# Rescheduling the next batch's layernorm work (statistics, aggregation, normalised features) to earlier, spread-out slots, and shortening GpSimd's mask look-ahead

A Trainium2 kernel in raw Bass, reviewed for correctness before it was run.

## The reference

~~~python
import numpy as np
import jax
import jax.numpy as jnp
def _softmax(x, axis=-1):
    return jax.nn.softmax(x, axis=axis)
def _gelu(x):
    return jax.nn.gelu(x, approximate=True)
def _silu(x):
    return jax.nn.silu(x)
def _sigmoid(x):
    return jax.nn.sigmoid(x)
def _layernorm(x, axis=-1, eps=1e-05):
    m = jnp.mean(x, axis=axis, keepdims=True)
    v = jnp.var(x, axis=axis, keepdims=True)
    return (x - m) / jnp.sqrt(v + eps)
def _scatter_add(tgt, idx, src, axis=0):
    return tgt.at[idx].add(src)
def _segment_sum(src, seg, n):
    return jax.ops.segment_sum(src, seg, n)
kernel_name = 'mk_adj_preln_d1_adj_r2_a41190'
def setup_inputs(seed: int=0):
    np.random.seed(seed)
    _w = jnp.asarray
    def _rec_inputs():
        import jax
        import jax.numpy as jnp
        _gk = jax.random.key(seed)
        x = -0.0005146 + 1 * jax.random.normal(jax.random.fold_in(_gk, 1), (8, 1024, 128), jnp.float32)
        _a = jax.random.bernoulli(jax.random.fold_in(_gk, 2), 0.015625, (8, 1024, 1024))
        adj = _a.astype(jnp.int32)
        return (x, adj)
    x, adj = _rec_inputs()
    def _L0_gnn_setup():
        import jax, jax.numpy as jnp
        import numpy as np
        B, N, C, OUT, S = (4, 1024, 128, 128, 25)
        DENSITY = 0.008
        key = jax.random.key(seed)
        kA, kX, kW = jax.random.split(key, 3)
        A = jax.random.bernoulli(kA, DENSITY, (B, N, N)).astype(jnp.int32)
        X = jax.random.normal(kX, (B, N, C), dtype=jnp.float32)
        W = jax.random.normal(kW, (2 * C, OUT), dtype=jnp.float32) * np.float32(1.0 / np.sqrt(2 * C))
        b = jnp.zeros((OUT,), dtype=jnp.float32)
        return {'A': A, 'X': X, 'W': W, 'b': b}
    _L0_gnn_all = _L0_gnn_setup()
    _L0_gnn_in = {k: v for k, v in _L0_gnn_all.items() if k in ('W', 'b')}
    del _L0_gnn_all
    return {'x': x, 'adj': adj, 'L0_gnn_W': _L0_gnn_in['W'], 'L0_gnn_b': _L0_gnn_in['b']}
def reference(x, adj, L0_gnn_W, L0_gnn_b):
    import jax
    import jax.numpy as jnp
    def _L0_gnn_ref(A, X, W, b):
        import jax, jax.numpy as jnp
        import numpy as np
        B, N, C, OUT, S = (4, 1024, 128, 128, 25)
        DENSITY = 0.008
        mask = A != 0
        neg_inf = jnp.float32(-jnp.inf)
        pri = -jnp.arange(N, dtype=jnp.float32)
        scores = jnp.where(mask, pri, neg_inf)
        vals, idx = jax.lax.top_k(scores, S)
        valid = vals > neg_inf
        feats = jax.vmap(lambda x, i: x[i])(X, idx)
        feats = jnp.where(valid[..., None], feats, neg_inf)
        agg = feats.max(axis=2)
        degree = mask.sum(axis=-1)
        agg = jnp.where((degree <= S)[..., None], jnp.maximum(agg, 0.0), agg)
        h = jnp.concatenate([X, agg], axis=-1)
        out = jax.nn.relu(jnp.einsum('bnf,fo->bno', h, W) + b)
        return out
    h = jnp.maximum(_layernorm(x, axis=-1), 0.0)
    x = x + _L0_gnn_ref(adj, h, L0_gnn_W, L0_gnn_b)
    return x
_drawn_inputs = setup_inputs
def setup_inputs(seed=0):
    import zlib
    import numpy as np
    out = dict(_drawn_inputs(seed))
    spreads = {'L0_gnn_b': (0.0, 0.1)}
    factors = {}
    for name, (base, spread) in spreads.items():
        noise = np.random.default_rng([zlib.crc32(name.encode()), seed]).standard_normal(out[name].shape)
        drawn = base * np.exp(spread * noise) if base else spread * noise
        out[name] = jnp.asarray(drawn.astype(out[name].dtype))
    for name, factor in factors.items():
        out[name] = (out[name] * factor).astype(out[name].dtype)
    return out
~~~

## The kernel before

This version passed the check below.

~~~python
from contextlib import ExitStack
import concourse.bass as bass
from concourse import mybir
F32 = mybir.dt.float32
F16 = mybir.dt.float16
I32 = mybir.dt.int32
ALU = mybir.AluOpType
ACT = mybir.ActivationFunctionType
P = 128
LIMIT = 25
EPS = 1e-5
SCALE = 4096.0
STATIC = 8
EDGE = 1050
MARK = 512
CODE_AT = MARK // 2
PAIR = 13
SHARED = 2 * STATIC - PAIR
FROM_ACT = (4, 5, 10, 12)
AHEAD_ACT = 6
ORDINALS = STATIC + 32
EXTRA = PAIR - STATIC
LOOKAHEAD = 3
ONEHOTS = 8
VALIDS = 4
WIDTH = 512
def adj_preln_kernel(nc, x, xT, adjT, W, b, outT):
    B, N, C = x.shape
    K = N // P
    H = N // WIDTH
    PREP = H * K
    PAIRS = K // 2
    SLOTS = PAIRS * PAIR
    BY_ACT = len(FROM_ACT)
    ORDER_AT = {2 + p * (SLOTS - 10) // PREP: p for p in range(PREP)}
    RENUMBER_AT = {n + 1: p for n, p in ORDER_AT.items()}
    DENSE_AT = {1: 0, 4: 1}
    TRANSPOSE_AT = {PAIR * (1 + half) + 2: half for half in range(H)}
    MAKE_H_AT = 2 * SLOTS // 3
    assert len(ORDER_AT) == PREP and H == 2
    WORD_STEPS = 16
    WORD_MAX = 5 + 8 * 5 + 64 + (LIMIT - STATIC) * (128 + 4096)
    def parts(t):
        return [(c, s) for c, s in ((0, t), (1, PAIR + 1 - t)) if s <= STATIC]
    BY_DVE = [(t, q) for t in range(1, PAIR + 1) if t not in FROM_ACT for q in range(len(parts(t)))]
    assert PAIRS * len(BY_DVE) % ONEHOTS == 0
    def onehot_index(pair, t, q):
        return pair * len(BY_DVE) + BY_DVE.index((t, q))
    ctx = ExitStack()
    with ctx:
        def sb(name, shape, dt):
            return ctx.enter_context(nc.sbuf_tensor(name, shape, dt))
        def sem(name):
            return ctx.enter_context(nc.semaphore(name))
        adj_in = sb("adj_in", [P, K, N], I32)
        nonedge = sb("nonedge", [P, K, N], F16)
        valid = sb("valid", [P, VALIDS, WIDTH], F16)
        code = sb("code", [P, 2, K, N], F16)
        onehot = sb("onehot", [P, ONEHOTS, N], F16)
        tail_onehot = sb("tail_onehot", [P, N], F16)
        extra_onehot = sb("extra_onehot", [P, 2, N], F16)
        x_in = sb("x_in", [P, K, C], F32)
        stats = sb("stats", [P, K, 6], F32)
        mv = sb("mv", [P, K, 2], F32)
        var_eps = sb("var_eps", [P, K], F32)
        rstd = sb("rstd", [P, K], F32)
        rstd_s = sb("rstd_s", [P, K], F32)
        mean_neg = sb("mean_neg", [P, K], F32)
        shift = sb("shift", [P, K], F32)
        h32 = sb("h32", [P, K, C], F32)
        h16 = sb("h16", [P, 2, 2, K, C], F16)
        hT = sb("hT", [P, N], F32)
        agg = sb("agg", [P, 2, N], F32)
        act_onehot = sb("act_onehot", [P, BY_ACT, N], F16)
        distance = sb("distance", [P, N], F16)
        xT_in = sb("xT_in", [P, N], F32)
        act_out = sb("act_out", [P, N], F32)
        out_sb = sb("out_sb", [P, N], F32)
        over = sb("over", [P, 2], F32)
        over_sum = sb("over_sum", [P, 1], F32)
        tail_f = sb("tail_f", [1, K + PAIRS], F32)
        over_a, over_b, fits_a, fits_b, clash, clash_bit, flag, flag_bit = (
            sb(name, [1, PAIRS], F32)
            for name in ("over_a", "over_b", "fits_a", "fits_b", "clash", "clash_bit", "flag", "flag_bit"))
        pair_word = sb("pair_word", [1, PAIRS + 1], F32)
        over_junk = sb("over_junk", [P, WIDTH], F16)
        tail_word = sb("tail_word", [1, 2, PAIRS + 1], I32)
        w_in = sb("w_in", [P, 2, C], F32)
        w_sb = sb("w_sb", [P, 2, C], F32)
        b_sb = sb("b_sb", [P, 1], F32)
        count_here = sb("count_here", [P, P], F16)
        count_rest = sb("count_rest", [P, P], F16)
        number = sb("number", [P, P], F16)
        ident = sb("ident", [P, P], F16)
        pick_row = sb("pick_row", [P, K, P], F16)
        iota_i = sb("iota_i", [P, K], I32)
        iota_s = sb("iota_s", [P, ORDINALS], I32)
        iota_f = sb("iota_f", [P, K], F32)
        valid_bias = sb("valid_bias", [P, K], F32)
        code_bias = sb("code_bias", [P, 1], F32)
        over_bias = sb("over_bias", [P, 1], F32)
        slot_code = sb("slot_code", [P, ORDINALS], F32)
        act_target = sb("act_target", [P, ORDINALS], F32)
        minus_half = sb("minus_half", [P, K], F32)
        gathered = [ctx.enter_context(nc.psum_tensor(f"gathered{i}", [P, N], F32)) for i in range(2)]
        ordinal_ps = ctx.enter_context(nc.psum_tensor("ordinal_ps", [P, WIDTH], F32))
        number_ps = ctx.enter_context(nc.psum_tensor("number_ps", [P, WIDTH], F32))
        degree_ps = ctx.enter_context(nc.psum_tensor("degree_ps", [P, WIDTH], F32))
        dense_ps = ctx.enter_context(nc.psum_tensor("dense_ps", [P, WIDTH], F32))
        adj_loaded = [sem(f"adj_loaded{k}") for k in range(K)]
        x_loaded = sem("x_loaded")
        xT_loaded = sem("xT_loaded")
        w_loaded = sem("w_loaded")
        const_set = sem("const_set")
        const_ready = sem("const_ready")
        flag_bit_set = sem("flag_bit_set")
        bias_ready = sem("bias_ready")
        w_ready = sem("w_ready")
        nonedge_ready = sem("nonedge_ready")
        ordinal_ready = sem("ordinal_ready")
        valid_ready = sem("valid_ready")
        number_ready = sem("number_ready")
        code_ready = sem("code_ready")
        over_ready = sem("over_ready")
        over_summed = sem("over_summed")
        tail_row = sem("tail_row")
        tail_step = sem("tail_step")
        distance_ready = sem("distance_ready")
        act_onehot_ready = sem("act_onehot_ready")
        last_added = sem("last_added")
        last_stored = sem("last_stored")
        tail_loaded = sem("tail_loaded")
        onehot_ready = sem("onehot_ready")
        gather_ready = sem("gather_ready")
        max_done = sem("max_done")
        extra_ready = sem("extra_ready")
        tail_onehot_ready = sem("tail_onehot_ready")
        tail_gather_ready = sem("tail_gather_ready")
        tail_max_done = sem("tail_max_done")
        agg_done = sem("agg_done")
        stats_part = sem("stats_part")
        stats_ready = sem("stats_ready")
        pool_step = sem("pool_step")
        norm_ready = sem("norm_ready")
        h32_ready = sem("h32_ready")
        hi_ready = sem("hi_ready")
        lo_ready = sem("lo_ready")
        dense_ready = sem("dense_ready")
        dense_read = sem("dense_read")
        added = sem("added")
        stored = sem("stored")
        passed = {name: sem(f"{name}_passed") for name in ("pool", "dve", "pe", "act")}
        def hold(eng, name, semaphore, value):
            eng.wait_ge(semaphore, value)
            eng.sem_inc(passed[name], 1)
        class Word:
            def __init__(self, eng, par, pair):
                word = eng.value_load(tail_word[0:1, par, pair:pair + 1], min_val=0, max_val=WORD_MAX)
                self.extra = (word & 7, (word >> 3) & 7)
                self.clash = (word >> 6) & 1
                self.over = ((word >> 7) & 31, (word >> 12) & 31)
        def flags_of(eng, name, b, par):
            hold(eng, name, tail_loaded, b + 1)
            return eng.value_load(tail_word[0:1, par, PAIRS:PAIRS + 1], min_val=0, max_val=2 ** PAIRS - 1)
        def tail(eng, name, b, par, pair, word, done, tail_slot):
            n_next = PAIR * (pair + 1)
            (extra_a, extra_b), (over_a, over_b), c = word.extra, word.over, word.clash
            with eng.If(over_a + over_b + c - extra_a - extra_b > 0):
                with eng.If(over_a - extra_a > 0):
                    with eng.Fori(STATIC + 1 + extra_a, STATIC + 1 + over_a) as s:
                        tail_slot(b, par, 2 * pair, n_next, s, done)
                with eng.If(over_b + c - extra_b > 0):
                    with eng.Fori(STATIC + 1 + extra_b - c * SHARED, STATIC + 1 + over_b) as s:
                        tail_slot(b, par, 2 * pair + 1, n_next, s, done)
                eng.sem_inc(passed[name], 1)
        def ordinal_first(half):
            return (ordinal_ps, dense_ps)[half][:, :]
        def degree_first(half):
            return (degree_ps[0:K + PAIRS, :], gathered[0][0:K + PAIRS, 0:WIDTH])[half]
        def number_first(half):
            return (number_ps[:, :], gathered[0][:, WIDTH:])[half]
        block = ctx.enter_context(nc.Block())
        @block.sync
        def _(sp):
            def load(nb, first):
                if not first:
                    sp.wait_ge(hi_ready, nb)
                    sp.wait_ge(stats_ready, nb)
                sp.dma_start(x_in[:, :, :], x[nb].rearrange("(k p) c -> p k c", p=P)).then_inc(x_loaded, 16)
                for k in range(K):
                    if not first:
                        sp.wait_ge(nonedge_ready, K * (nb - 1) + k + 1)
                    sp.dma_start(adj_in[:, k, :], adjT[nb, k * P:(k + 1) * P, :]).then_inc(adj_loaded[k], 16)
            def load_xT(nb, first):
                if not first:
                    sp.wait_ge(added, nb + 1)
                sp.dma_start(xT_in[:, :], xT[nb]).then_inc(xT_loaded, 16)
            load(0, True)
            for part in range(2):
                sp.dma_start(w_in[:, part, :], W[part * C:(part + 1) * C, :]).then_inc(w_loaded, 16)
            sp.dma_start(b_sb[:, :], b.rearrange("(o u) -> o u", u=1)).then_inc(w_loaded, 16)
            load_xT(0, True)
            load(1, False)
            with sp.Fori(2, B) as nb:
                load(nb, False)
                load_xT(nb - 1, False)
            load_xT(B - 1, False)
            for half in range(H):
                cols = slice(half * WIDTH, (half + 1) * WIDTH)
                sp.wait_ge(last_added, half + 1)
                sp.dma_start(outT[B - 1, :, cols], out_sb[:, cols]).then_inc(last_stored, 16)
            sp.wait_ge(stored, 16 * (B - 1))
            sp.wait_ge(last_stored, 16 * H)
        @block.gpsimd
        def _(pool):
            pool.sem_inc(added, 1)
            n_set = 0
            for t, v in ((count_here, 1.0), (count_rest, 1.0), (number, 1.0), (ident, 0.0), (pick_row, 0.0),
                         (minus_half, -0.5), (over_bias, float(P - PAIR))):
                pool.memset(t[:, :] if len(t.shape) == 2 else t[:, :, :], v).then_inc(const_set, 1)
                n_set += 1
            pool.iota(iota_i[:, :], [[P, K]], base=0, channel_multiplier=1).then_inc(const_set, 1)
            pool.iota(iota_s[:, :], [[1, ORDINALS]], base=0, channel_multiplier=0).then_inc(const_set, 1)
            n_set += 2
            pool.wait_ge(const_set, n_set)
            for t, sign, base in ((count_here, 1, 0), (number, 1, 0), (count_rest, -1, -1)):
                pool.affine_select(out=t[:, :], in_=t[:, :], compare_op=ALU.is_ge, fill=0.0, base=base,
                                   pattern=[[sign, P]], channel_multiplier=-sign).then_inc(const_set, 1)
            pool.tensor_copy(iota_f[:, :], iota_i[:, :]).then_inc(const_set, 1)
            pool.tensor_copy(slot_code[:, :], iota_s[:, :]).then_inc(const_set, 1)
            n_set += 5
            pool.wait_ge(const_set, n_set)
            for t, diagonal in ((count_here, 1.0 - EDGE), (count_rest, float(EDGE)), (number, 1.0 + MARK),
                                (ident, 1.0)):
                pool.affine_select(out=t[:, :], in_=t[:, :], compare_op=ALU.not_equal, fill=diagonal, base=0,
                                   pattern=[[-1, P]], channel_multiplier=1).then_inc(const_ready, 1)
            for k in range(K):
                pool.memset(pick_row[:, k, k:k + 1], 1.0).then_inc(const_ready, 1)
                pool.memset(pick_row[:, k, K + k // 2:K + k // 2 + 1], 1.0).then_inc(const_ready, 1)
            pool.memset(over_bias[0:K, :], P / 2 - STATIC).then_inc(const_ready, 1)
            for pair in range(PAIRS):
                pool.memset(flag_bit[0:1, pair:pair + 1], 2.0 ** pair).then_inc(flag_bit_set, 1)
            pool.wait_ge(flag_bit_set, PAIRS)
            pool.tensor_scalar(valid_bias[:, :], iota_f[:, :], -1.0, LIMIT - 0.5, ALU.mult, ALU.add).then_inc(bias_ready, 1)
            pool.tensor_scalar(act_target[:, :], slot_code[:, :], -1.0, -float(CODE_AT), ALU.mult, ALU.add).then_inc(bias_ready, 1)
            pool.tensor_scalar(code_bias[:, :], iota_f[:, 0:1], 0.5, 0.5, ALU.mult, ALU.add).then_inc(bias_ready, 1)
            def nonedges(nb, ks):
                for k in ks:
                    hold(pool, "pool", adj_loaded[k], 16 * (nb + 1))
                    if not (isinstance(nb, int) and nb == 0):
                        hold(pool, "pool", ordinal_ready, PREP * (nb - 1) + min(PREP, (H - 1) * K + k + 2))
                    pool.tensor_scalar(nonedge[:, k, :], adj_in[:, k, :], 0.0, None, ALU.is_equal).then_inc(nonedge_ready, 1)
            def norm(nb):
                hold(pool, "pool", stats_ready, nb + 1)
                if not (isinstance(nb, int) and nb == 0):
                    hold(pool, "pool", h32_ready, nb)
                pool.tensor_scalar(var_eps[:, :], mv[:, :, 1], EPS, None, ALU.add).then_inc(pool_step, 1)
                pool.tensor_scalar(mean_neg[:, :], mv[:, :, 0], -1.0, None, ALU.mult).then_inc(pool_step, 1)
                hold(pool, "pool", pool_step, 4 * nb + 2)
                pool.tensor_tensor(rstd[:, :], var_eps[:, :], minus_half[:, :], ALU.pow).then_inc(pool_step, 1)
                hold(pool, "pool", pool_step, 4 * nb + 3)
                pool.tensor_scalar(rstd_s[:, :], rstd[:, :], SCALE, None, ALU.mult).then_inc(pool_step, 1)
                hold(pool, "pool", pool_step, 4 * nb + 4)
                pool.tensor_tensor(shift[:, :], mean_neg[:, :], rstd_s[:, :], ALU.mult).then_inc(norm_ready, 1)
            def low_part(nb, par):
                pool.wait_ge(hi_ready, nb + 1)
                pool.tensor_tensor(h16[:, par, 1, :, :], h32[:, :, :], h16[:, par, 0, :, :], ALU.subtract).then_inc(lo_ready, 1)
            def tail_counts(nb, par):
                ROWS = K + PAIRS
                pool.wait_ge(over_ready, H * (nb + 1))
                pool.tensor_tensor(over_sum[0:ROWS, :], over[0:ROWS, 0:1], over[0:ROWS, 1:2], ALU.add).then_inc(over_summed, 1)
                hold(pool, "pool", over_summed, nb + 1)
                pool.dma_start(tail_f[0:1, 0:ROWS], over_sum[0:ROWS, :]).then_inc(tail_row, 16)
                hold(pool, "pool", tail_row, 16 * (nb + 1))
                first, second = (tail_f[0:1, 0:K].rearrange("u (p c) -> u p c", c=2)[:, :, c] for c in range(2))
                clashes = tail_f[0:1, K:ROWS]
                step = [0]
                def small(op, *args):
                    op(*args).then_inc(tail_step, 1)
                    step[0] += 1
                def written():
                    hold(pool, "pool", tail_step, WORD_STEPS * nb + step[0])
                most = float(LIMIT - STATIC)
                small(pool.tensor_scalar, clash[:, :], clashes, 1.0, None, ALU.min)
                small(pool.tensor_scalar, over_a[:, :], first, most, 128.0, ALU.min, ALU.mult)
                small(pool.tensor_scalar, over_b[:, :], second, most, 4096.0, ALU.min, ALU.mult)
                small(pool.tensor_scalar, clash_bit[:, :], clashes, 1.0, 64.0, ALU.min, ALU.mult)
                small(pool.tensor_scalar, fits_a[:, :], first, float(EXTRA), None, ALU.min)
                small(pool.tensor_scalar, fits_b[:, :], second, float(EXTRA), 8.0, ALU.min, ALU.mult)
                written()
                small(pool.tensor_tensor, over_a[:, :], over_a[:, :], over_b[:, :], ALU.add)
                small(pool.tensor_scalar, clash[:, :], clash[:, :], -1.0, 1.0, ALU.mult, ALU.add)
                small(pool.tensor_tensor, fits_a[:, :], fits_a[:, :], fits_b[:, :], ALU.add)
                written()
                small(pool.tensor_tensor, over_a[:, :], over_a[:, :], clash_bit[:, :], ALU.add)
                small(pool.tensor_tensor, fits_a[:, :], fits_a[:, :], clash[:, :], ALU.mult)
                written()
                small(pool.tensor_scalar, flag[:, :], over_a[:, :], 1.0, None, ALU.min)
                small(pool.tensor_tensor, pair_word[0:1, 0:PAIRS], over_a[:, :], fits_a[:, :], ALU.add)
                written()
                small(pool.tensor_tensor, flag[:, :], flag[:, :], flag_bit[:, :], ALU.mult)
                written()
                small(pool.tensor_tensor, flag[:, 0:2], flag[:, 0:2], flag[:, 2:4], ALU.add)
                written()
                small(pool.tensor_tensor, pair_word[0:1, PAIRS:], flag[:, 0:1], flag[:, 1:2], ALU.add)
                written()
                assert step[0] == WORD_STEPS and PAIRS == 4
                pool.tensor_copy(tail_word[0:1, par, :], pair_word[0:1, :]).then_inc(tail_loaded, 1)
            def finish(b):
                pool.wait_ge(dense_read, 4 * b + 5)
                pool.wait_ge(xT_loaded, 16 * (b + 1))
                if not (isinstance(b, int) and b == 0):
                    pool.wait_ge(stored, 16 * b)
                pool.tensor_tensor(out_sb[:, :], act_out[:, :], xT_in[:, :], ALU.add).then_inc(added, 1)
                pool.wait_ge(added, b + 2)
                pool.dma_start(outT[b], out_sb[:, :]).then_inc(stored, 16)
            norm(0)
            low_part(0, 0)
            tail_counts(0, 0)
            nonedges(1, range(K // 2))
            with pool.Fori(1, B - 1) as nb:
                par = nb & 1
                nonedges(nb, range(K // 2, K))
                norm(nb)
                low_part(nb, par)
                nonedges(nb + 1, range(K // 2))
                tail_counts(nb, par)
                finish(nb - 1)
            nonedges(B - 1, range(K // 2, K))
            norm(B - 1)
            low_part(B - 1, (B - 1) & 1)
            tail_counts(B - 1, (B - 1) & 1)
            finish(B - 2)
        @block.scalar
        def _(act):
            act.sem_inc(dense_read, 1)
            act.wait_ge(bias_ready, 3)
            act.wait_ge(const_ready, 4 + 2 * K + 1)
            def edges(nb, p):
                half, k = divmod(p, K)
                act.wait_ge(ordinal_ready, PREP * nb + p + 1)
                if not (isinstance(nb, int) and nb == 0 and p < VALIDS):
                    act.wait_ge(number_ready, PREP * nb + p - VALIDS + 1)
                act.activation(valid[:, p % VALIDS, :], ordinal_ps[:, :], ACT.Sign,
                               bias=valid_bias[:, k:k + 1]).then_inc(valid_ready, 1)
            def codes(nb, par, p):
                half, k = divmod(p, K)
                act.wait_ge(number_ready, PREP * nb + p + 1)
                if p == 0 and not (isinstance(nb, int) and nb < 2):
                    act.wait_ge(agg_done, nb - 1)
                act.activation(code[:, par, k, half * WIDTH:(half + 1) * WIDTH], number_ps[:, :], ACT.Identity,
                               bias=code_bias[:, :], scale=0.5).then_inc(code_ready, 1)
                if k == K - 1:
                    count_over(nb, half, degree_ps[0:K + PAIRS, :])
            def count_over(nb, half, degrees):
                if not (isinstance(nb, int) and nb == 0):
                    act.wait_ge(over_summed, nb)
                if half:
                    act.wait_ge(over_ready, H * nb + half)
                act.activation(over_junk[0:K + PAIRS, :], degrees, ACT.Relu,
                               bias=over_bias[0:K + PAIRS, :], scale=0.5,
                               accum_out=over[0:K + PAIRS, half:half + 1]).then_inc(over_ready, 1)
            def edges_first(p):
                k, half = divmod(p, H)
                act.wait_ge(ordinal_ready, p + 1)
                if p >= VALIDS:
                    act.wait_ge(number_ready, p - VALIDS + 1)
                act.activation(valid[:, p % VALIDS, :], ordinal_first(half), ACT.Sign,
                               bias=valid_bias[:, k:k + 1]).then_inc(valid_ready, 1)
            def make_h(nb, par):
                act.wait_ge(x_loaded, 16 * (nb + 1))
                act.wait_ge(norm_ready, nb + 1)
                if not (isinstance(nb, int) and nb == 0):
                    act.wait_ge(lo_ready, nb)
                for k in range(K):
                    last = act.activation(h32[:, k, :], x_in[:, k, :], ACT.Relu, bias=shift[:, k:k + 1],
                                          scale=rstd_s[:, k:k + 1])
                last.then_inc(h32_ready, 1)
                act.wait_ge(h32_ready, nb + 1)
                act.activation(h16[:, par, 0, :, :], h32[:, :, :], ACT.Copy).then_inc(hi_ready, 1)
            def copy_hT(b, half):
                act.wait_ge(dense_ready, 4 * b + half + 1)
                act.activation(hT[:, half * WIDTH:(half + 1) * WIDTH], dense_ps[:, :], ACT.Copy).then_inc(dense_read, 1)
            def relu_out(b, half):
                act.wait_ge(dense_ready, 4 * b + 3 + half)
                if half == 0:
                    act.wait_ge(added, b + 1)
                act.activation(act_out[:, half * WIDTH:(half + 1) * WIDTH], dense_ps[:, :], ACT.Relu,
                               bias=b_sb[:, :]).then_inc(dense_read, 1)
            def make_onehot(b, par, j):
                pair, t = j // BY_ACT, FROM_ACT[j % BY_ACT]
                (c, ordinal), = parts(t)
                k = 2 * pair + c
                if not (isinstance(b, int) and b == 0 and pair == 0):
                    act.wait_ge(gather_ready, SLOTS * b + PAIR * (pair - 1) + t)
                hold(act, "act", act_onehot_ready, PAIRS * BY_ACT * b + j + 1)
                act.activation(distance[:, :], code[:, par, k, :], ACT.Abs,
                               bias=act_target[:, ordinal:ordinal + 1]).then_inc(distance_ready, 1)
                act.wait_ge(distance_ready, PAIRS * BY_ACT * b + j + 1)
                act.activation(act_onehot[:, j % BY_ACT, :], distance[:, :], ACT.Relu, bias=1.0,
                               scale=-1.0).then_inc(act_onehot_ready, 1)
            ACT_AT = {(j // BY_ACT) * PAIR + FROM_ACT[j % BY_ACT] - 1 - AHEAD_ACT: j for j in range(PAIRS * BY_ACT)}
            def body(b, par, par_next, first, last):
                for n in range(SLOTS):
                    if not last and n in ORDER_AT:
                        edges(b + 1, ORDER_AT[n])
                    if not last and n in RENUMBER_AT:
                        codes(b + 1, par_next, RENUMBER_AT[n])
                    if n in ACT_AT:
                        make_onehot(b, par, ACT_AT[n])
                    elif not last and n - SLOTS in ACT_AT:
                        make_onehot(b + 1, par_next, ACT_AT[n - SLOTS])
                    if not first and n in DENSE_AT:
                        relu_out(b - 1, DENSE_AT[n])
                    if n in TRANSPOSE_AT:
                        copy_hT(b, TRANSPOSE_AT[n])
                    if n == MAKE_H_AT and not last:
                        make_h(b + 1, par_next)
            for p in range(H):
                edges_first(p)
            make_h(0, 0)
            for p in range(H, PREP):
                edges_first(p)
            act.wait_ge(number_ready, PREP)
            for half in range(H):
                count_over(0, half, degree_first(half))
            act.sem_inc(act_onehot_ready, 1)
            for n in range(-AHEAD_ACT, 0):
                if n in ACT_AT:
                    make_onehot(0, 0, ACT_AT[n])
            act.wait_ge(w_loaded, 48)
            body(0, 0, 1, True, False)
            with act.Fori(1, B - 1) as b:
                body(b, b & 1, (b + 1) & 1, False, False)
            body(B - 1, (B - 1) & 1, 0, False, True)
            for half in range(H):
                relu_out(B - 1, half)
        @block.vector
        def _(dve):
            def stats_of(nb, k):
                if k == 0:
                    dve.wait_ge(x_loaded, 16 * (nb + 1))
                dve.bn_stats(stats[:, k, :], x_in[:, k, :]).then_inc(stats_part, 1)
            def means_of(nb, k):
                if k == 0:
                    hold(dve, "dve", stats_part, K * (nb + 1))
                    if not (isinstance(nb, int) and nb == 0):
                        hold(dve, "dve", norm_ready, nb)
                last = dve.bn_aggr(mv[:, k, :], stats[:, k, :])
                if k == K - 1:
                    last.then_inc(stats_ready, 1)
            def make_onehots(b, par, n):
                pair, t = n // PAIR, n % PAIR + 1
                if t in FROM_ACT:
                    return
                for q, (c, s) in enumerate(parts(t)):
                    k = 2 * pair + c
                    if s == (1 if c == 0 else STATIC):
                        dve.wait_ge(code_ready, H * (k + 1) if isinstance(b, int) and b == 0
                                    else PREP * b + (H - 1) * K + k + 1)
                    dve.tensor_scalar(onehot[:, onehot_index(pair, t, q) % ONEHOTS, :], code[:, par, k, :],
                                      float(CODE_AT + s), None, ALU.is_equal).then_inc(onehot_ready, 1)
            def take_max(b, par, n):
                dve.wait_ge(gather_ready, SLOTS * b + n + 1)
                if n == 0:
                    dve.tensor_scalar(agg[:, par, :], gathered[0][:, :], 0.0, None, ALU.max).then_inc(max_done, 1)
                else:
                    dve.wait_ge(max_done, SLOTS * b + n)
                    dve.tensor_tensor(agg[:, par, :], gathered[n % 2][:, :], agg[:, par, :], ALU.max).then_inc(max_done, 1)
            def tail_slot(b, par, k, n_next, s, done):
                dve.reg_add(done, done, 1)
                d = dve.snap(done)
                dve.tensor_scalar(tail_onehot[:, :], code[:, par, k, :], float(CODE_AT), slot_code[:, bass.ds(s, 1)],
                                  ALU.subtract, ALU.is_equal).then_inc(tail_onehot_ready, 1)
                dve.wait_ge(tail_gather_ready, d)
                dve.wait_ge(max_done, SLOTS * b + n_next)
                dve.tensor_tensor(agg[:, par, :], gathered[n_next % 2][:, :], agg[:, par, :], ALU.max).then_inc(tail_max_done, 1)
                hold(dve, "dve", tail_max_done, d)
            def make_extra(par, pair, t, extras):
                c, s = (1, PAIR + 1 - t) if t <= EXTRA else (0, t)
                dve.reg_add(extras, extras, 1)
                dve.tensor_scalar(extra_onehot[:, t % 2, :], code[:, par, 2 * pair + c, :], float(CODE_AT + s), None,
                                  ALU.is_equal).then_inc(extra_ready, 1)
            def body(b, par, par_next, last, done, extras):
                def step(n):
                    ahead = n + LOOKAHEAD
                    if ahead < SLOTS:
                        make_onehots(b, par, ahead)
                    elif not last:
                        make_onehots(b + 1, par_next, ahead - SLOTS)
                    take_max(b, par, n)
                    if not last and 2 * K <= n < 3 * K:
                        stats_of(b + 1, n - 2 * K)
                    if not last and 3 * K <= n < 4 * K:
                        means_of(b + 1, n - 3 * K)
                flags = flags_of(dve, "dve", b, par)
                for pair in range(PAIRS):
                    def steps(first, last_t):
                        for t in range(first, last_t + 1):
                            step(PAIR * pair + t - 1)
                    def extra(t):
                        make_extra(par, pair, t, extras)
                    with dve.If((flags >> pair) & 1 > 0):
                        word = Word(dve, par, pair)
                        extra_a, extra_b = word.extra
                        with dve.If(extra_b > 1):
                            for t in range(1, EXTRA):
                                if t > 1:
                                    steps(t - 1, t - 1)
                                with dve.If(extra_b > EXTRA - t):
                                    extra(t)
                        with dve.Else():
                            steps(1, EXTRA - 2)
                        with dve.If(extra_b > 0):
                            extra(EXTRA)
                        steps(EXTRA - 1, STATIC - 1)
                        with dve.If(extra_a > 0):
                            extra(STATIC + 1)
                        steps(STATIC, STATIC)
                        with dve.If(extra_a > 1):
                            for t in range(STATIC + 2, PAIR + 1):
                                with dve.If(extra_a > t - STATIC - 1):
                                    extra(t)
                                steps(t - 1, t - 1)
                        with dve.Else():
                            steps(STATIC + 1, PAIR - 1)
                        steps(PAIR, PAIR)
                        tail(dve, "dve", b, par, pair, word, done, tail_slot)
                    with dve.Else():
                        steps(1, PAIR)
                dve.wait_ge(max_done, SLOTS * (b + 1))
                dve.sem_inc(agg_done, 1)
            for k in range(K):
                stats_of(0, k)
            for k in range(K):
                means_of(0, k)
            def codes_first(k):
                for half in range(H):
                    dve.wait_ge(number_ready, H * k + half + 1)
                    dve.tensor_scalar(code[:, 0, k, half * WIDTH:(half + 1) * WIDTH], number_first(half), 0.5,
                                      code_bias[:, :], ALU.mult, ALU.add).then_inc(code_ready, 1)
            for k in range(K):
                dve.wait_ge(adj_loaded[k], 16)
                dve.tensor_scalar(nonedge[:, k, :], adj_in[:, k, :], 0.0, None, ALU.is_equal).then_inc(nonedge_ready, 1)
                if k == 1:
                    dve.wait_ge(bias_ready, 3)
                if k:
                    codes_first(k - 1)
            codes_first(K - 1)
            dve.wait_ge(w_loaded, 48)
            dve.tensor_scalar(w_sb[:, :, :], w_in[:, :, :], 1.0 / SCALE, None, ALU.mult).then_inc(w_ready, 1)
            for n in range(LOOKAHEAD):
                make_onehots(0, 0, n)
            done = dve.alloc_register("tail_slots_done")
            extras = dve.alloc_register("extras_made")
            dve.reg_mov(done, 0)
            dve.reg_mov(extras, 0)
            body(0, 0, 1, False, done, extras)
            with dve.Fori(1, B - 1) as b:
                body(b, b & 1, (b + 1) & 1, False, done, extras)
            body(B - 1, (B - 1) & 1, 0, True, done, extras)
            dve.wait_ge(xT_loaded, 16 * B)
            dve.wait_ge(stored, 16 * (B - 1))
            for half in range(H):
                cols = slice(half * WIDTH, (half + 1) * WIDTH)
                dve.wait_ge(dense_read, 4 * B + half)
                dve.tensor_tensor(out_sb[:, cols], act_out[:, cols], xT_in[:, cols], ALU.add).then_inc(last_added, 1)
        @block.tensor
        def _(pe):
            pe.wait_ge(const_ready, 4 + 2 * K)
            def order(nb, p):
                half, k = divmod(p, K)
                cols = slice(half * WIDTH, (half + 1) * WIDTH)
                pe.wait_ge(nonedge_ready, K * nb + k + 1)
                if not (isinstance(nb, int) and nb == 0 and p == 0):
                    pe.wait_ge(valid_ready, PREP * nb + p)
                if k:
                    pe.matmul(ordinal_ps[:, :], count_rest[:, :], nonedge[:, k - 1, cols], start=False, stop=False,
                              skip_group_check=True)
                pe.matmul(ordinal_ps[:, :], count_here[:, :], nonedge[:, k, cols], start=(k == 0), stop=True,
                          skip_group_check=True).then_inc(ordinal_ready, 1)
            def renumber(nb, p):
                half, k = divmod(p, K)
                pe.wait_ge(valid_ready, PREP * nb + p + 1)
                if not (isinstance(nb, int) and nb == 0 and p == 0):
                    pe.wait_ge(code_ready, PREP * nb + p)
                if k == 0 and not (isinstance(nb, int) and nb == 0 and half == 0):
                    pe.wait_ge(over_ready, H * nb + half)
                pe.matmul(degree_ps[:, :], pick_row[:, k, :], valid[:, p % VALIDS, :], start=(k == 0), stop=(k == K - 1),
                          skip_group_check=True)
                pe.matmul(number_ps[:, :], number[:, :], valid[:, p % VALIDS, :], start=True,
                          stop=True).then_inc(number_ready, 1)
            def products(buf, par, k, hot, start, stop):
                for part in range(2):
                    for half in range(H):
                        cols = slice(half * WIDTH, (half + 1) * WIDTH)
                        last = pe.matmul(buf[:, cols], h16[:, par, part, k, :], hot[:, cols],
                                         start=(start and part == 0), stop=(stop and part == 1))
                return last
            def hot_of(b, pair, t, q):
                if t in FROM_ACT:
                    j = pair * BY_ACT + FROM_ACT.index(t)
                    pe.wait_ge(act_onehot_ready, PAIRS * BY_ACT * b + j + 2)
                    return act_onehot[:, j % BY_ACT, :]
                i = onehot_index(pair, t, q)
                pe.wait_ge(onehot_ready, PAIRS * len(BY_DVE) * b + i + 1)
                return onehot[:, i % ONEHOTS, :]
            def gather(b, par, n, clash=False, extras=None):
                pair, t = n // PAIR, n % PAIR + 1
                if n > 1 or not (isinstance(b, int) and b == 0):
                    pe.wait_ge(max_done, SLOTS * b + n - 1)
                taken = parts(t)[:1] if clash else parts(t)
                for q, (c, s) in enumerate(taken):
                    last = products(gathered[n % 2], par, 2 * pair + c, hot_of(b, pair, t, q), q == 0,
                                    q == len(taken) - 1 and extras is None)
                if extras is not None:
                    pe.reg_add(extras, extras, 1)
                    pe.wait_ge(extra_ready, pe.snap(extras))
                    last = products(gathered[n % 2], par, 2 * pair + (1 if t <= EXTRA else 0), extra_onehot[:, t % 2, :],
                                    False, True)
                last.then_inc(gather_ready, 1)
            def tail_slot(b, par, k, n_next, s, done):
                pe.reg_add(done, done, 1)
                d = pe.snap(done)
                pe.wait_ge(max_done, SLOTS * b + n_next - 1)
                pe.wait_ge(tail_onehot_ready, d)
                products(gathered[n_next % 2], par, k, tail_onehot, True, True).then_inc(tail_gather_ready, 1)
                hold(pe, "pe", tail_max_done, d)
            def transpose_h(b, par, half):
                pe.wait_ge(dense_read, 4 * b + half + 1)
                chunks = WIDTH // P
                for q in range(chunks):
                    for part in range(2):
                        last = pe.matmul(dense_ps[:, q * P:(q + 1) * P], h16[:, par, part, half * chunks + q, :],
                                         ident[:, :], start=(part == 0), stop=(part == 1))
                last.then_inc(dense_ready, 1)
            def dense(b, par, half):
                cols = slice(half * WIDTH, (half + 1) * WIDTH)
                if half == 0:
                    pe.wait_ge(agg_done, b + 1)
                pe.wait_ge(dense_read, 4 * b + 3 + half)
                pe.matmul(dense_ps[:, :], w_sb[:, 0, :], hT[:, cols], start=True, stop=False)
                pe.matmul(dense_ps[:, :], w_sb[:, 1, :], agg[:, par, cols], start=False, stop=True).then_inc(dense_ready, 1)
            def body(b, par, par_next, first, last, done, extras):
                pe.wait_ge(lo_ready, b + 1)
                def step(n, **how):
                    gather(b, par, n, **how)
                    if not last and n in ORDER_AT:
                        order(b + 1, ORDER_AT[n])
                    if not last and n in RENUMBER_AT:
                        renumber(b + 1, RENUMBER_AT[n])
                    if not first and n in DENSE_AT:
                        dense(b - 1, 1 - par, DENSE_AT[n])
                    if n in TRANSPOSE_AT:
                        transpose_h(b, par, TRANSPOSE_AT[n])
                flags = flags_of(pe, "pe", b, par)
                for pair in range(PAIRS):
                    def steps(first_t, last_t, **how):
                        for t in range(first_t, last_t + 1):
                            step(PAIR * pair + t - 1, **how)
                    def step_if(condition, t):
                        with pe.If(condition):
                            steps(t, t, extras=extras)
                        with pe.Else():
                            steps(t, t)
                    with pe.If((flags >> pair) & 1 > 0):
                        word = Word(pe, par, pair)
                        extra_a, extra_b = word.extra
                        with pe.If(extra_b > 1):
                            for t in range(1, EXTRA):
                                step_if(extra_b > EXTRA - t, t)
                        with pe.Else():
                            steps(1, EXTRA - 1)
                        step_if(extra_b > 0, EXTRA)
                        with pe.If(word.clash > 0):
                            steps(EXTRA + 1, STATIC, clash=True)
                        with pe.Else():
                            steps(EXTRA + 1, STATIC)
                        step_if(extra_a > 0, STATIC + 1)
                        with pe.If(extra_a > 1):
                            for t in range(STATIC + 2, PAIR + 1):
                                step_if(extra_a > t - STATIC - 1, t)
                        with pe.Else():
                            steps(STATIC + 2, PAIR)
                        tail(pe, "pe", b, par, pair, word, done, tail_slot)
                    with pe.Else():
                        steps(1, PAIR)
            def order_first(p):
                k, half = divmod(p, H)
                cols = slice(half * WIDTH, (half + 1) * WIDTH)
                pe.wait_ge(nonedge_ready, k + 1)
                if k:
                    pe.wait_ge(valid_ready, p - H + 1)
                    pe.matmul(ordinal_first(half), count_rest[:, :], nonedge[:, k - 1, cols], start=False, stop=False,
                              skip_group_check=True)
                pe.matmul(ordinal_first(half), count_here[:, :], nonedge[:, k, cols], start=(k == 0), stop=True,
                          skip_group_check=True).then_inc(ordinal_ready, 1)
            def renumber_first(p):
                k, half = divmod(p, H)
                pe.wait_ge(valid_ready, p + 1)
                if k:
                    pe.wait_ge(code_ready, p - H + 1)
                pe.matmul(degree_first(half), pick_row[:, k, 0:K + PAIRS], valid[:, p % VALIDS, :], start=(k == 0),
                          stop=(k == K - 1), skip_group_check=True)
                pe.matmul(number_first(half), number[:, :], valid[:, p % VALIDS, :], start=True,
                          stop=True).then_inc(number_ready, 1)
            for p in range(H):
                order_first(p)
            for p in range(PREP):
                if p + H < PREP:
                    order_first(p + H)
                renumber_first(p)
            pe.wait_ge(code_ready, PREP)
            pe.wait_ge(over_ready, H)
            pe.wait_ge(w_ready, 1)
            done = pe.alloc_register("tail_slots_done")
            extras = pe.alloc_register("extras_taken")
            pe.reg_mov(done, 0)
            pe.reg_mov(extras, 0)
            body(0, 0, 1, True, False, done, extras)
            with pe.Fori(1, B - 1) as b:
                body(b, b & 1, (b + 1) & 1, False, False, done, extras)
            body(B - 1, (B - 1) & 1, 0, False, True, done, extras)
            for half in range(H):
                dense(B - 1, (B - 1) & 1, half)
def kernel(x, adj, L0_gnn_W, L0_gnn_b):
    import numpy as np
    import concourse.bacc as bacc
    from concourse.bass_utils import run_bass_kernel_spmd
    x = np.asarray(x)
    arrays = {
        "x": np.ascontiguousarray(x),
        "x_by_channel": np.ascontiguousarray(x.transpose(0, 2, 1)),
        "adj_by_source": np.ascontiguousarray(np.asarray(adj).transpose(0, 2, 1)),
        "W": np.ascontiguousarray(L0_gnn_W),
        "b": np.ascontiguousarray(L0_gnn_b),
    }
    nc = bacc.Bacc("TRN2", target_bir_lowering=False, num_devices=1)
    args = [nc.dram_tensor(name, a.shape, mybir.dt.from_np(a.dtype), kind="ExternalInput").ap()
            for name, a in arrays.items()]
    B, N, C = x.shape
    out = nc.dram_tensor("out_by_channel", (B, C, N), F32, kind="ExternalOutput").ap()
    adj_preln_kernel(nc, *args, out)
    r = run_bass_kernel_spmd(nc, [arrays], core_ids=[0])
    return np.ascontiguousarray(r.results[0]["out_by_channel"].transpose(0, 2, 1))
~~~

## The change

While one batch's gathers run, the kernel prepares the next batch's normalised features. The change moves the `bn_stats` and `bn_aggr` calls eight slots earlier. It also splits the eight ScalarE activations that build `h32`, so that one is issued per slot from slot 26 to slot 33 instead of all in a burst at slot 34. GpSimd builds two non-edge blocks ahead instead of four, so it reaches the pair-word computation for the coming batch sooner.

~~~diff
--- before.py
+++ after.py
@@ -35,9 +35,12 @@
     ORDER_AT = {2 + p * (SLOTS - 10) // PREP: p for p in range(PREP)}
     RENUMBER_AT = {n + 1: p for n, p in ORDER_AT.items()}
     DENSE_AT = {1: 0, 4: 1}
     TRANSPOSE_AT = {PAIR * (1 + half) + 2: half for half in range(H)}
-    MAKE_H_AT = 2 * SLOTS // 3
+    STATS_AT = {K + k: k for k in range(K)}
+    MEANS_AT = {2 * K + k: k for k in range(K)}
+    MAKE_H_AT = {3 * K + 2 + k: k for k in range(K)}
+    AHEAD_NONEDGES = K // 4
     assert len(ORDER_AT) == PREP and H == 2
     WORD_STEPS = 16
     WORD_MAX = 5 + 8 * 5 + 64 + (LIMIT - STATIC) * (128 + 4096)
     def parts(t):
@@ -316,18 +319,18 @@
                 pool.dma_start(outT[b], out_sb[:, :]).then_inc(stored, 16)
             norm(0)
             low_part(0, 0)
             tail_counts(0, 0)
-            nonedges(1, range(K // 2))
+            nonedges(1, range(AHEAD_NONEDGES))
             with pool.Fori(1, B - 1) as nb:
                 par = nb & 1
-                nonedges(nb, range(K // 2, K))
+                nonedges(nb, range(AHEAD_NONEDGES, K))
                 norm(nb)
                 low_part(nb, par)
-                nonedges(nb + 1, range(K // 2))
+                nonedges(nb + 1, range(AHEAD_NONEDGES))
                 tail_counts(nb, par)
                 finish(nb - 1)
-            nonedges(B - 1, range(K // 2, K))
+            nonedges(B - 1, range(AHEAD_NONEDGES, K))
             norm(B - 1)
             low_part(B - 1, (B - 1) & 1)
             tail_counts(B - 1, (B - 1) & 1)
             finish(B - 2)
@@ -366,16 +369,18 @@
                 if p >= VALIDS:
                     act.wait_ge(number_ready, p - VALIDS + 1)
                 act.activation(valid[:, p % VALIDS, :], ordinal_first(half), ACT.Sign,
                                bias=valid_bias[:, k:k + 1]).then_inc(valid_ready, 1)
-            def make_h(nb, par):
-                act.wait_ge(x_loaded, 16 * (nb + 1))
-                act.wait_ge(norm_ready, nb + 1)
-                if not (isinstance(nb, int) and nb == 0):
-                    act.wait_ge(lo_ready, nb)
-                for k in range(K):
-                    last = act.activation(h32[:, k, :], x_in[:, k, :], ACT.Relu, bias=shift[:, k:k + 1],
-                                          scale=rstd_s[:, k:k + 1])
+            def make_h(nb, par, k):
+                if k == 0:
+                    act.wait_ge(x_loaded, 16 * (nb + 1))
+                    act.wait_ge(norm_ready, nb + 1)
+                    if not (isinstance(nb, int) and nb == 0):
+                        act.wait_ge(lo_ready, nb)
+                last = act.activation(h32[:, k, :], x_in[:, k, :], ACT.Relu, bias=shift[:, k:k + 1],
+                                      scale=rstd_s[:, k:k + 1])
+                if k < K - 1:
+                    return
                 last.then_inc(h32_ready, 1)
                 act.wait_ge(h32_ready, nb + 1)
                 act.activation(h16[:, par, 0, :, :], h32[:, :, :], ACT.Copy).then_inc(hi_ready, 1)
             def copy_hT(b, half):
@@ -413,13 +418,14 @@
                     if not first and n in DENSE_AT:
                         relu_out(b - 1, DENSE_AT[n])
                     if n in TRANSPOSE_AT:
                         copy_hT(b, TRANSPOSE_AT[n])
-                    if n == MAKE_H_AT and not last:
-                        make_h(b + 1, par_next)
+                    if n in MAKE_H_AT and not last:
+                        make_h(b + 1, par_next, MAKE_H_AT[n])
             for p in range(H):
                 edges_first(p)
-            make_h(0, 0)
+            for k in range(K):
+                make_h(0, 0, k)
             for p in range(H, PREP):
                 edges_first(p)
             act.wait_ge(number_ready, PREP)
             for half in range(H):
@@ -488,12 +494,12 @@
                         make_onehots(b, par, ahead)
                     elif not last:
                         make_onehots(b + 1, par_next, ahead - SLOTS)
                     take_max(b, par, n)
-                    if not last and 2 * K <= n < 3 * K:
-                        stats_of(b + 1, n - 2 * K)
-                    if not last and 3 * K <= n < 4 * K:
-                        means_of(b + 1, n - 3 * K)
+                    if not last and n in STATS_AT:
+                        stats_of(b + 1, STATS_AT[n])
+                    if not last and n in MEANS_AT:
+                        means_of(b + 1, MEANS_AT[n])
                 flags = flags_of(dve, "dve", b, par)
                 for pair in range(PAIRS):
                     def steps(first, last_t):
                         for t in range(first, last_t + 1):
~~~

## The check

The check is the build for the chip, then a run in the instruction-level simulator with its race detector on. The run must end, and the outputs must be finite and agree with the reference within bounds. The ways it can end:

A. it passes
B. a data race: two accesses to the same memory (SBUF, PSUM or DRAM) that nothing orders, a PSUM bank conflict among them
C. a semaphore race: a wait that different increments can meet, or an increment or clear that is not ordered with a wait and can change what the wait sees
D. deadlock or hang: instructions wait on each other for ever, whether the build finds the cycle, the simulator stops, or the run times out
E. NaN or inf turns up in an output or on the way
F. wrong values: finite, but they differ from the reference by more than the check allows
G. a read of memory that was never written or still holds another tile's data, or an access out of bounds
H. the build refuses the kernel: no space, an operand or instruction that the hardware rules do not allow, or a check of the builder such as low-precision accumulation
I. the chip stops the program with an error

## The review, before the run

Numbers used: K=8, H=2, PREP=16, SLOTS=52, B=8. `STATS_AT` is slots 8–15, `MEANS_AT` is 16–23, `MAKE_H_AT` is 26–33, and `AHEAD_NONEDGES` is 2. All keys are below 52, and each slot is emitted exactly once on every If/Else path.

**Deadlock from the shorter look-ahead (least trusted place).** In body b, PE runs `order(b+1, p)` at slots 2, 4, 7, 9, and so on, and needs block k = p mod 8.
- Blocks 0 and 1 are made by GpSimd before `tail_counts(b)`. Blocks 2–7 now follow `finish(b-1)`.
- `finish(b-1)` waits for `dense_read >= 4*b+1`, which is `relu_out` at ScalarE slots 1 and 4. That needs PE's `dense` at slots 1 and 4.
- Within PE's slot 4, `order` (p=1, block 1) precedes `dense`. Block 1 is already there, so `dense` is reached. Block 2 is first needed at slot 7, so no cycle forms. A look-ahead of one would have deadlocked; two is the minimum.
- `finish(b-1)` also needs xT of batch b-1. SP loads that after `added >= b`, which is `finish(b-2)` in the previous GpSimd trip.

**Deadlock from the earlier normalisation.**
- ScalarE stops at slot 26 for `norm_ready >= b+2`. GpSimd's `norm(b+1)` follows blocks 2–7, whose `ordinal_ready` waits concern batch b and were met in body b-1. It then needs `stats_ready` from VectorE slot 23.
- VectorE slot 23 needs gather 23. The ScalarE one-hots up to gather 22 are issued by ScalarE slot 16. PE's renumber 7 at slot 21 needs `edges` 7 at ScalarE slot 20. All of this precedes ScalarE slot 26.
- VectorE's slot 8 waits for `x_loaded >= 16*(b+2)`. SP issued that load after `hi_ready` and `stats_ready` reached b+1, both in body b-1.
- `low_part(b+1)` waits for slot 33. `nonedges(b+2, 0..1)` then needs SP's `load(b+2)`, which depends only on `hi_ready`, `stats_ready` and block counts already reached.

**`h32`.** The `lo_ready >= nb` wait stands at k=0 and precedes the later pieces in program order. `low_part` of the previous batch has itself waited for that batch's copy. `h32_ready` is incremented only by k=7, and the Copy waits for it. The old burst also had a single increment on its last piece.

**`rstd_s`, `shift`.** `norm(nb)` holds on `h32_ready >= nb`, which now comes after all eight spread reads.

**`x_in`.** The next load waits for `hi_ready` and `stats_ready`, so every activation and `bn_stats` read is finished.

**`stats`, `mv`.** The eight `stats_part` increments end at slot 15, before the hold at slot 16. `mv` reuse holds on `norm_ready >= nb`. The next batch's `bn_stats` comes many `max_done` waits after the old `bn_aggr`.

**`nonedge`.** For blocks 0 and 1 the waits are `16*nb+10` and `16*nb+11`. The last readers are p=9 and p=10, so both are covered. In the first batch, whose p order differs, block k's last reader is p=min(15, 2k+3), and the count min(16, k+10) covers it. Blocks are still incremented in order 0–7, so PE's `K*nb+k+1` counts hold. The tail after the loop uses the same split, so none is lost or made twice.

**`adj_in`.** Each reload still waits for its own block's `nonedge_ready`.

**`h16`.** The high part of parity `par_next` is rewritten at slot 33, after ScalarE has waited on PE orders of body b. Body b-1's gathers are therefore complete.

**Lost ordering in `tail_counts`.** GpSimd no longer waits for ordinals 12 and 13 before it, but `over_ready` follows all sixteen preparations.

**Control flow.** Moved waits land inside nested If blocks, but the former placement already put waits and `bn_aggr` at such depths.

**PSUM, shapes, numerics.** Bank use and operands are unchanged. Every activation has the same slice, scale and bias, so results are identical.

A: 90%, B: 3%, C: 1%, D: 4%, E: 0.3%, F: 0.7%, G: 0.3%, H: 0.5%, I: 0.2%

Forecast: A

## The result

The version passed the check.

## Which parts matter

Each of these was run through the same check:

- the change without its part at lines 320 to 329 (from `nonedges(1, range(K // 2))`) of the kernel before: passed the check

## Why

The result is a pass. Besides the kernel before, which passed, the only other run shown is the change without its GpSimd look-ahead part, with `range(K // 2)` kept, and it passed too. So the moved statistics and the split `make_h` hold with a look-ahead of four as well as two. The rest is reading, with K=8, SLOTS=52, PREP=16.

**Look-ahead of two blocks.** In PE's `step`, the order is gather, `order`, `renumber`, then `dense`. At slot 4 of a body b inside the loop, `order(b + 1, 1)` needs block 1. GpSimd has made it, because `nonedges(nb + 1, range(AHEAD_NONEDGES))` stands before `tail_counts(nb, par)`, and body b, before its first gather, calls `flags_of`, which waits for that count's `tail_loaded`.

PE therefore reaches the second `dense(b - 1, ...)` at slot 4. ScalarE's `relu_out` then raises `dense_read` to 4b+1, which is what `finish(b - 1)` waits for. Block 2 is first needed at slot 7.

A look-ahead of one would close a cycle:
- PE at slot 4 would wait in `order` for block 1, ahead of its `dense` in code order.
- GpSimd makes block 1 only after `finish(b - 1)`.
- `finish(b - 1)` waits for the `relu_out` fed by that `dense`.

This was not run.

**Position of `make_h`.** ScalarE stops at slot 26 on `act.wait_ge(norm_ready, nb + 1)`. That needs `stats_ready` from VectorE slot 23, and so gather 23 on PE. Before gather 23, PE must pass renumber 7 at slot 21, which needs `edges` 7, at ScalarE slot 20. The ScalarE one-hot for gather 22 is made at slot 16. All of this precedes slot 26 in ScalarE's code.

Writing `2 * K + 2 + k` for the first slot would put the wait at slot 18, before `edges` 7. PE would then stop at slot 21, gathers 22 and 23 would not come, and `norm_ready` would not rise. This was not run.

**`h32` and its inputs.** The `lo_ready` wait stands at `k == 0`, ahead of the other seven pieces on the same engine. Only the last piece increments `h32_ready`. The Copy waits for it, and `norm` holds on it before rewriting `rstd_s` and `shift`. An increment on every piece would have made eight per batch, so that the Copy and `norm` could pass early. This was not run.

**`x_in` and `h16`.** The next `x_in` load waits for `hi_ready` and `stats_ready`, so both readers are done. The high part of the other parity is rewritten at slot 33. ScalarE has by then waited for PE orders of the same body, which follow all gathers of the body before.

**`nonedge`.** For block k the wait is `PREP * (nb - 1) + min(PREP, (H - 1) * K + k + 2)`. Blocks 0 and 1 need orders 9 and 10 of the earlier batch finished, which are counts 10 and 11. The two ranges meet at `AHEAD_NONEDGES`, in the loop and in the tail alike, so each batch after the first, whose blocks VectorE makes, gets blocks 0 to 7 once and in order.

**`stats` and `mv`.** The eight `bn_stats` end at slot 15. The hold on `stats_part` is at slot 16, followed by the hold on `norm_ready`.

The evidence does not settle whether the look-ahead part would pass alone, whether either part saves time, or whether `If` paths that this input does not take also hold.

## On a chip

No run on a chip is shown, so the gain in time and the behaviour under the chip's own engine timing stay open. The skill's overview says the engines run in parallel and synchronise only through semaphores. The waits traced above should therefore carry over, but that is reading and not a measurement.

## The review in hindsight

The forecast was right. The deciding step was to place `order` before `dense` within PE's slot 4, count `dense_read` to `4*b+1`, and see that block 1 is made before `tail_counts(b)` while block 2 is first needed at slot 7. The second was the chain from ScalarE slot 26 back through VectorE slot 23 to `edges` 7 at ScalarE slot 20. The run with the look-ahead part left out fits the review's separate treatment of the two deadlock questions.

One step is incomplete. The review says SP's `load(b+2)` "depends only on `hi_ready`, `stats_ready` and block counts already reached". SP runs in order, and `load_xT(nb - 1, False)` at the end of the trip before it stands on `sp.wait_ge(added, nb + 1)`. For `load(b+2)` this means `added >= b+1`, which `finish(b-1)` supplies. That `finish` comes earlier in GpSimd's code than the `nonedges(b+2, ...)` that waits for the load, so no cycle forms and the conclusion stands.

The statement that a look-ahead of one would deadlock agrees with the code, but was not run.

## What to carry to other kernels

When work is moved to an earlier slot or a look-ahead is shortened, list the code order on each engine and trace each moved wait back to its producer, including every wait that stands ahead of that producer on its own engine. When a burst is split over slots, check that the first piece still carries the entry waits and only the last piece the increment, so that every count stays as before. Two parts of one change need separate arguments; here the rest also passed with the look-ahead part left out.
